# Transformer layer with self-attention, cross-attention and a gated mixture of experts

A Trainium2 kernel in raw Bass, and a series of changes to it. Each change is traced through the code, then its result is given.

The kernel runs four groups of 512 tokens through self-attention (phase 0), cross-attention (phase 1) and an expert feed-forward (phase 2). Most matrix operands are split into a rounded half, usually written by ACT, and a remainder, written by DVE or Pool, and `three` on PE sums three products of the halves. `steps` assigns the attention jobs to numbered slots, and `run` walks the slots of a group, 16 by default, on each engine in the order of that engine's list, with the tail of the previous group and the head of the next one overlapped. The eight PSUM tensors are shared: in phase 0 `A1` holds a value projection in `A1[:, 0:D]` and, near the turn of a group, transposed parts of the next group's tokens in `A1[:, D:2 * D]`. Counted semaphores, whose targets are mostly computed by `nth`, `xte` and `xpe`, order the engines.

## The inputs

The reference program's inputs, by name, type and shape:

~~~text
x: float32 [16, 128, 256]
ctx_1024: float32 [16, 128, 256]
mask_1x1xSxS2_bk0: bool [1, 1, 128, 128]
L0_attn_W_Q: float32 [16, 64, 256]
L0_attn_b_Q: float32 [16, 64]
L0_attn_W_K: float32 [16, 64, 256]
L0_attn_b_K: float32 [16, 64]
L0_attn_W_V: float32 [16, 64, 256]
L0_attn_b_V: float32 [16, 64]
L0_attn_W_O: float32 [16, 256, 64]
L0_attn_b_O: float32 [256]
L0_xattn_Wq: float32 [256, 256]
L0_xattn_bq: float32 [256]
L0_xattn_Wk: float32 [256, 256]
L0_xattn_bk: float32 [256]
L0_xattn_Wv: float32 [256, 256]
L0_xattn_bv: float32 [256]
L0_xattn_Wo: float32 [256, 256]
L0_xattn_bo: float32 [256]
L0_ffn_gate_w: float32 [8, 256]
L0_ffn_gate_b: float32 [8]
L0_ffn_rms_w: float32 [8]
L0_ffn_w1: float32 [8, 256, 512]
L0_ffn_b1: float32 [8, 512]
L0_ffn_w2: float32 [8, 512, 256]
L0_ffn_b2: float32 [8, 256]
~~~

## The kernel

This version passes the check below. Parts that the changes do not touch are left out, as marked.

~~~python
from collections import namedtuple
from contextlib import ExitStack
import concourse.bass as bass
from concourse import mybir
F32 = mybir.dt.float32
F32R = mybir.dt.float32r
U8 = mybir.dt.uint8
ALU = mybir.AluOpType
ACT = mybir.ActivationFunctionType
AX = mybir.AxisListType
P = 128
D = 256
KD = D // P
GROUPS = 4
TILES = 4
GT = TILES * P
QUADS = 16
PERIOD = QUADS
HEADS = 16
DH1, DH2 = 64, 16
CHUNKS1 = HEADS * DH1 // P
EXPERTS, HID = 8, 512
MCH = EXPERTS * HID // P
PIECE = 512
N1, N2 = 16, 4
LN_EPS = 1e-5
F32_EPS = 1.1920928955078125e-07
MASKED = -2.0 ** 60
# ... lines 29 to 31 left out
NBIAS = BK2 + 2
Count = namedtuple("Count", "credit per")
def nth(count, ph, g, i):
    return count.credit + GROUPS * sum(count.per[:ph]) + g * count.per[ph] + i + 1
SLOT = Count(0, (16, 16, 0))
SLOT_F1 = Count(1, (16, 16, 0))
OUT = Count(0, (16, 8, 0))
OUT_F1 = Count(1, (16, 8, 0))
PART = Count(0, (16, 0, 0))
SPLIT = Count(0, (16, 2, 0))
# ... lines 42 to 44 left out
QK = Count(0, (16, 4, 0))
QK_F1 = Count(1, (16, 4, 0))
KHALF = Count(0, (8, 0, 0))
VJ = Count(0, (16, 2, 0))
VJ_F1 = Count(1, (16, 2, 0))
OPROJ = Count(2, (8, 2, 0))
GRP = Count(0, (1, 1, 1))
GRP_F1 = Count(1, (1, 1, 1))
CTX = Count(0, (0, 1, 0))
MSTEP = Count(0, (0, 0, MCH))
MSTEP_F2 = Count(2, (0, 0, MCH))
MSTEP_F4 = Count(4, (0, 0, MCH))
def xte(ph, g, k):
    return (g if ph == 1 else g + GROUPS if ph == 2 else 0) * KD + k + 1
def xpe(ph, g, i):
    return (g - 1 if ph == 0 else GROUPS - 1) * 4 + i + 1
LNST = Count(0, (TILES, TILES, TILES))
KQ_IN = 9 * 16
STAGED = 2 * 16
def build(nc, x, ctxT, mask, pieces, gateT, biases, rows, out):
    with ExitStack() as ctx:
        def sb(name, shape, dt):
            return ctx.enter_context(nc.sbuf_tensor(name, shape, dt))
        def bank(name):
            return ctx.enter_context(nc.psum_tensor(name, [P, 512], F32))
        def sem(name):
            return ctx.enter_context(nc.semaphore(name))
        arena = sb("arena", [P, MCH * 2 * PIECE], F32R)
        work = (N1 + N2) * 2 * PIECE
        def piece(i, lo, k, a, b):
            at = i * 2 * PIECE + lo * PIECE + k * 256
            return arena[:, at + a:at + b]
        def region(cols):
            nonlocal work
            at = work
            work += cols
            return arena[:, at:at + cols]
        V = region(4096).rearrange("p (r t h s c) -> p r t h s c", r=2, t=TILES, h=4, s=2)
        K = region(4096).rearrange("p (r s b h c) -> p r s b h c", r=2, s=2, b=TILES, h=2)
        Q = region(2048).rearrange("p (r s c) -> p r s c", r=2, s=2)
        AT = region(2048).rearrange("p (r s c) -> p r s c", r=2, s=2)
# ... lines 86 to 88 left out
        KEYS = (N1 + N2) * 2 * PIECE + 4096
        KP = arena[:, KEYS:KEYS + 2048].rearrange("p (r s c) -> p r s c", r=2, s=2)
        KS = arena[0:96, 4096:12288].rearrange("p (r u h t) -> p r u h t", r=2, u=4, h=2)
        QS = arena[0:96, 12288:16384].rearrange("p (r u t) -> p r u t", r=2, u=4)
        PT = sb("PT", [P, 2, 2, 512], F32R)
        XT = sb("XT", [P, 2, KD, GT], F32R)
        CT = [sb("CT", [P, 2, KD, GT], F32R)[:, :, :, :],
              arena[:, KEYS + 2048:KEYS + 4096].rearrange("p (s k t) -> p s k t", s=2, k=KD)]
        XA = arena[:, 8192:10240].rearrange("p (s k t) -> p s k t", s=2, k=KD)
# ... lines 98 to 127 left out
        stage = nc.dram_tensor("stage", (2, 2, 2, P, GT), F32, kind="Internal").ap()
        A0, A1, S0, S1, T, O, Y0, Y1 = (bank(n) for n in ("A0", "A1", "S0", "S1", "T", "O", "Y0", "Y1"))
        S, Y = (S0, S1), (Y0, Y1)
        H = (S0, S1, A0, A1)
# ... lines 132 to 177 left out
        xt_hi = sem("xt_hi")
        xt_lo = sem("xt_lo")
        c_hi = sem("c_hi")
        c_lo = sem("c_lo")
# ... lines 182 to 208 left out
        LGV = 12
        XT_AT = 3
        SCORES = (7, 11)
        BOTH = (0, 1)
# ... lines 213 to 215 left out
        V1 = ({9: (0, BOTH), 10: (1, BOTH)},
              {12: (0, (0,)), 13: (0, (1,)), 14: (1, (0,)), 15: (1, (1,))})
        XT1 = ((3, 4), (2, 3))
        ALL = tuple(range(TILES))
        STATS1 = ({0: ALL}, {-6: ALL[:2], -5: ALL[2:]})
        AGGR1 = (0, -4)
        NORM1 = ({1: ALL}, {-1: ALL[:2], 0: ALL[2:]})
        NORM_PARTED = {-3: ALL[:2], -2: ALL[2:]}
        PARTS_AT = -1
        RESIDUAL1 = (QUADS + 6, QUADS + 1)
        CROSS = ((0, 1), (0, 0), (1, 0), (1, 1))
        def opening(g):
            return isinstance(g, int) and g == 0
        def parted(ph, g):
            return ph == 0 and not opening(g) or ph == 1 and opening(g)
        def tokens_t(ph, g):
            if ph == 0:
                return XT if g % 2 else CT[0]
            return XA if ph == 1 and opening(g) else XT
        def steps(name, ph, g, v, lag=0):
            v -= lag
            if name == "quad":
                q = v - SCORES[ph]
                return [(q,)] if 0 <= q < QUADS else []
            if name in ("qk", "v"):
                if ph == 0:
                    j = v - XT_AT - 1
                    return [(j, BOTH)] if 0 <= j < 16 else []
                jobs = (QK1 if name == "qk" else V1)[g > 0]
                return [jobs[v]] if v in jobs else []
            if name in ("qk_out", "v_out"):
                return [(j,) for j, halves in steps(name.split("_")[0], ph, g, v - 1) if 1 in halves]
            if name == "proj":
                q = v - SCORES[ph]
                if ph == 0:
                    return [(q // 2, (2 * (q % 2), 2 * (q % 2) + 1))] if 0 <= q < QUADS else []
                return {8: [(0, (0, 1))], 9: [(0, (2, 3))], 16: [(1, (0, 1))],
                        17: [(1, (2, 3))]}.get(q, [])
            if name in ("residual", "bias"):
                at = QUADS - 1 if ph == 0 else RESIDUAL1[g == GROUPS - 1]
                if name == "residual":
                    return [()] if v - SCORES[ph] == at else []
                part = v - SCORES[ph] - at - ((2, 0)[g == GROUPS - 1] if ph == 1 else 1)
                return [(part,)] if 0 <= part < 2 else []
            ahead = ph == 2 or ph == 1 and g > 0
            if name in ("xp", "xp_out"):
                part = v - PARTS_AT - (name == "xp_out")
                return [(part,)] if parted(ph, g) and 0 <= part < 4 else []
            if parted(ph, g) and name in ("stats", "norm", "aggr"):
                tiles = {"stats": STATS1[1], "norm": NORM_PARTED, "aggr": {AGGR1[1]: None}}[name]
                return [] if v not in tiles else [()] if name == "aggr" else [(tiles[v],)]
            if parted(ph, g) and name[:2] == "xt":
                return []
            if name in ("stats", "norm"):
                tiles = (STATS1 if name == "stats" else NORM1)[ahead]
                return [(tiles[v],)] if v in tiles else []
            if name == "aggr":
                return [()] if v == AGGR1[ahead] else []
            if name in ("xt0", "xt1"):
                k = int(name[2])
                return [()] if v == (XT1[g > 0][k] if ph == 1 else XT_AT + k) else []
            if name in ("xt0_out", "xt1_out"):
                return steps(name[:3], ph, g, v - (ph == 1 and g > 0))
            if name == "ctx":
                return [(g + 1, v - 11)] if ph == 1 and g + 1 < GROUPS and 11 <= v < 15 else []
            raise ValueError(name)
        def run(order, does, ph, g, earlier, slots=PERIOD, later=()):
            for n in range(slots):
                kind = earlier[0][0] if earlier and n < TURN else min(ph, 1)
                if ph == 0 and opening(g) and n < SCORES[0]:
                    kind = -1
                for name, what, lags in order[kind]:
                    for p, gg, v in [(*e, n + (i + 1) * PERIOD) for i, e in reversed([*enumerate(earlier)])] \
                            + [(ph, g, n)] + [(*e, n - PERIOD) for e in later]:
                        if p < 2 or name in ("stats", "aggr", "norm", "xt0", "xt1"):
                            for args in steps(what, p, gg, v, lags[min(p, 1)]):
                                does[name](p, gg, *args)
                if name_extra := does.get("slot"):
# ... lines 294 to 304 left out
        DRAIN = 20
        TURN = 8
        LEAD = 4
        def v2(g, lo, job):
            return V2[g % 2][:, lo, 2 * job:2 * job + 2, :, :].rearrange(
                "p t u (h c) -> p (t u) h c", h=4)[:, :, 0:4:3, :]
        def bank1(g, i):
            return (A0, A1)[(i + (g == 0)) % 2]
        def v2_raw(g, job):
            return bank1(g, 4 + job)[:, :].rearrange("p (u h c) -> p u h c", h=2, c=DH2)
        def w_order(i):
            return WEIGHTS.index(i) + 1
        def w_piece(j):
            return WEIGHTS[j]
        def weight_ready(eng, j):
            i = WEIGHTS[j]
            if i in BY_DVE:
                eng.wait_ge(w_split, BY_DVE.index(i) + 1)
            else:
                eng.wait_ge(w_low, BY_POOL.index(i) + 1)
        def weight_slots(g, n):
            return {(0, 0): (1,), (0, 1): (0,), (0, 2): (2,), (0, 4): (4,), (0, 5): (5, 6), (0, 6): (8, 3),
                    (0, 7): (9, 10), (0, 8): (7,), (0, 9): (12,), (0, 10): (13,), (0, 11): (14,),
                    (0, 12): (11,), (0, 14): (15,), (1, 4): (16,), (1, 6): (17,), (1, 8): (18,),
                    (1, 10): (19,)}.get((g, n), ())
        WEIGHTS = [i for g in range(2) for n in range(PERIOD) for i in weight_slots(g, n)]
        LOW_BY_DVE = {(0, 0): (1,), (0, 2): (0, 2), (0, 5): (4,), (0, 7): (8,), (0, 10): (12,), (1, 5): (16,)}
        BY_DVE = [i for slot in LOW_BY_DVE.values() for i in slot]
        BY_POOL = [i for i in WEIGHTS if i not in BY_DVE]
        def bank_qk(ph, g, job):
            if ph == 0:
                return {1: S1, 3: Y1}.get(job, A0) if opening(g) else A0
            return bank1(g, job)
        def bank_v(g, job):
            return {1: O, 2: T}.get(job, A1) if opening(g) else A1
        PE_ORDER = (
            (("scores", "quad", (0, 0)), ("proj", "proj", (4, 6)),
             ("pv", "quad", (2, 5)), ("transpose", "quad", (1, 3)), ("xp", "xp", (0, 0)),
             ("v", "v", (0, 0)), ("qk", "qk", (0, 0))),
            (("pv", "quad", (2, 5)), ("scores", "quad", (0, 0)), ("proj", "proj", (4, 6)),
             ("xt1", "xt1", (0, 0)), ("v", "v", (0, 0)), ("qk", "qk", (0, 0)),
             ("xt0", "xt0", (0, 0)), ("transpose", "quad", (1, 3))),
            (("xt1", "xt1", (0, 0)), ("qk", "qk", (0, 0)), ("v", "v", (0, 0)), ("xt0", "xt0", (0, 0))))
        ACT_ORDER = (
            (("probs", "quad", (2, 4)), ("xp", "xp_out", (0, 0)), ("v", "v_out", (0, 0)),
             ("qk", "qk_out", (0, 0)), ("exp", "quad", (0, 1)), ("out", "quad", (2, 5))),
            (("probs", "quad", (2, 4)), ("exp", "quad", (0, 1)), ("out", "quad", (2, 5)),
             ("xt1", "xt1_out", (0, 0)), ("v", "v_out", (0, 0)), ("qk", "qk_out", (0, 0)),
             ("xt0", "xt0_out", (0, 0))),
            (("xt1", "xt1_out", (0, 0)), ("qk", "qk_out", (0, 0)), ("v", "v_out", (0, 0)),
             ("xt0", "xt0_out", (0, 0))))
        DVE_ORDER = (
            (("inverse", "quad", (1, 2)), ("out", "quad", (3, 5)), ("probs", "quad", (2, 4)),
             ("max", "quad", (0, 0)), ("residual", "residual", (4, 6)),
             ("v", "v_out", (0, 0)), ("xp", "xp_out", (0, 0)), ("qk", "qk_out", (0, 0)), ("stats", "stats", (0, 0)),
             ("aggr", "aggr", (0, 0)), ("norm", "norm", (0, 0))),
            (("inverse", "quad", (1, 2)), ("probs", "quad", (2, 4)), ("out", "quad", (3, 5)),
             ("max", "quad", (0, 0)), ("xt1", "xt1_out", (0, 0)), ("v", "v_out", (0, 0)),
             ("qk", "qk_out", (0, 0)), ("xt0", "xt0_out", (0, 0)), ("stats", "stats", (0, 0)),
             ("aggr", "aggr", (0, 0)), ("norm", "norm", (0, 0)), ("residual", "residual", (4, 6))),
            (("xt1", "xt1_out", (0, 0)), ("qk", "qk_out", (0, 0)), ("v", "v_out", (0, 0)),
             ("stats", "stats", (0, 0)), ("aggr", "aggr", (0, 0)), ("norm", "norm", (0, 0)),
             ("xt0", "xt0_out", (0, 0))))
        POOL_ORDER = (
            (("normalise", "quad", (1, 2)), ("out_hi", "quad", (3, 5)), ("out_low", "quad", (3, 6)),
             ("bias", "bias", (4, 6)), ("aggr", "aggr", (0, 0)),
             ("ctx", "ctx", (0, 0))),
            (("normalise", "quad", (1, 2)), ("out_hi", "quad", (3, 5)), ("out_low", "quad", (3, 6)),
             ("bias", "bias", (4, 6)), ("aggr", "aggr", (0, 0)),
             ("ctx", "ctx", (0, 0))),
            (("aggr", "aggr", (0, 0)),))
        block = ctx.enter_context(nc.Block())
        @block.sync
        def _(sp):
            def tokens(g):
                sp.dma_start(xs[:, TILES * g:TILES * (g + 1), :], x[g]).then_inc(x_in[g > 0], 16)
            def context(g):
                sp.dma_start(craw[:, :].rearrange("p (k t) -> p k t", k=KD),
                             ctxT[g]).then_inc(c_in, 16)
# ... lines 384 to 393 left out
            def experts(g):
                for j in range(4):
                    if isinstance(g, int):
                        weight_ready(sp, N1 + N2 - 4 + j)
                    else:
                        sp.wait_ge(e_split, g * 4 + j - 3)
                    sp.dma_start(wst[:, j, :], pieces[N1 + N2 + g * 4 + j]).then_inc(w_in[j], 16)
# ... lines 401 to 447 left out
        def _(pe):
            def three(acc, lhs, rhs, first=True, last=True, shared=False):
                for i, (a, b) in enumerate(((0, 0), (0, 1), (1, 0))):
                    mm = pe.matmul(acc, lhs[a], rhs[b], start=first and i == 0,
                                   stop=last and i == 2, skip_group_check=shared)
                return mm
            def tokens_done(ph, g, k):
                if parted(ph, g):
                    pe.wait_ge(xp_lo, xpe(ph, g, 3))
                else:
                    pe.wait_ge(xt_lo, xte(ph, g, k))
            def bank_free(g, i):
                if g > 0 and i == 0:
                    pe.wait_ge(v_lo, nth(VJ_F1, 1, g - 1, g == 1))
                elif g == 0 and i == 0:
                    pe.wait_ge(v_lo, nth(VJ_F1, 0, GROUPS - 1, 15))
                    pe.wait_ge(xp_lo, xpe(1, g, 3))
                elif g == 0 and i == 1:
                    pe.wait_ge(qk_lo, nth(QK_F1, 0, GROUPS - 1, 15))
                elif g > 0 and i < 3:
                    pe.wait_ge(xt_lo, xte(1, g, i - 1))
                else:
                    pe.wait_ge(qk_lo, nth(QK_F1, 1, g, i - 2))
            def project_qk(ph, g, job, halves):
                if ph == 0:
                    c, is_k = job // 2, (job + 1) % 2
                    i, col, src, bank = 4 * (c // 2) + is_k, (c % 2) * P, tokens_t(ph, g), bank_qk(ph, g, job)
                    if not (opening(g) and job in (0, 1, 3)):
                        pe.wait_ge(qk_lo, nth(QK_F1, ph, g, job - 2 if opening(g) and job == 2 else job - 1))
# ... lines 477 to 480 left out
                else:
                    c, is_k = CROSS[job]
                    i, col, src, bank = N1 + is_k, c * P, CT[g % 2] if is_k else tokens_t(1, g), bank1(g, job)
                    if 0 in halves:
                        bank_free(g, job)
# ... lines 486 to 489 left out
                weight_ready(pe, w_order(i) - 1)
                for k in halves:
                    mm = three(bank[:, :], [piece(i, s, k, col, col + P) for s in (0, 1)],
                               [src[:, s, k, :] for s in (0, 1)], k == 0, k == KD - 1)
                if 1 in halves:
                    mm.then_inc(qk_ps, 1)
            def project_v(ph, g, job, halves):
                if ph == 0:
                    if not (opening(g) and job < 3):
                        pe.wait_ge(v_lo, nth(VJ_F1, ph, g, 0 if opening(g) and job == 3 else job - 1))
                    if job == 0:
                        tokens_done(ph, g, KD - 1)
                    if job == 15:
                        pe.wait_ge(xp_lo, xpe(0, g + 1, 3))
                    i, src, bank = 4 * (job // 4) + 2, tokens_t(ph, g), bank_v(g, job)
                    tiles = [(job % 4, 0)]
                else:
                    if 0 in halves:
                        bank_free(g, 4 + job)
                    pe.wait_ge(c_lo, nth(CTX, 1, g, 0))
                    i, src, bank = N1 + 2, CT[g % 2], bank1(g, 4 + job)
                    tiles = [(2 * job + h, h * D) for h in halves]
                weight_ready(pe, w_order(i) - 1)
                for t, to in tiles:
                    for k in range(KD):
                        mm = three(bank[:, to:to + D],
                                   [src[:, s, k, t * P:(t + 1) * P] for s in (0, 1)],
                                   [piece(i, s, k, 0, D) for s in (0, 1)],
                                   k == 0, k == KD - 1)
                if 1 in halves:
                    mm.then_inc(v_ps, 1)
            def scores(ph, g, n):
                c = n // 2
# ... lines 523 to 546 left out
            def transpose_probs(ph, g, n):
                pe.wait_ge(normed, nth(SLOT, ph, g, n))
                pe.wait_ge(pt_lo, nth(SLOT_F1, ph, g, n - 1))
                if ph == 0 and opening(g) and n == 0:
                    pe.wait_ge(v_lo, nth(VJ_F1, ph, g, 2))
                for u in range(4):
                    mm = pe.transpose(T[:, u * P:(u + 1) * P], probs[:, n % 4, u * P:(u + 1) * P],
                                      ident[:, :])
                mm.then_inc(pt_ps, 1)
            def probs_v(ph, g, n):
                c = n // 2
                pe.wait_ge(pt_lo, nth(SLOT_F1, ph, g, n))
                if ph == 0 or n % 2 == 0:
                    pe.wait_ge(o_sum, nth(OUT_F1, ph, g, (n if ph == 0 else n // 2) - 1))
                if ph == 0:
                    cp = c // 2
                    if n % 4 < 2:
                        pe.wait_ge(v_lo, nth(VJ_F1, ph, g, 4 * cp + 2 * (n % 2) + 1))
                    for u in range(4):
                        b, h = 2 * (n % 2) + u // 2, u % 2
# ... lines 567 to 573 left out
                else:
                    if n < 2:
                        pe.wait_ge(v_lo, nth(VJ_F1, ph, g, n))
                    for u in range(4):
                        b, h = 2 * (n % 2) + u // 2, u % 2
# ... lines 579 to 583 left out
            def project_out(ph, g, c, tiles):
# ... lines 585 to 601 left out
                if tiles[-1] == TILES - 1:
                    mm.then_inc(oproj, 1)
            def transpose_tokens(ph, g, banks, free, halves=range(KD)):
                pe.wait_ge(ln_x, nth(GRP, ph, g, 0))
                for k in halves:
                    if free[k]:
                        pe.wait_ge(*free[k])
                    for t in range(TILES):
                        mm = pe.transpose(banks[k][:, t * P:(t + 1) * P], xn[:, t, k * P:(k + 1) * P],
                                          ident[:, :])
                    mm.then_inc(xt_ps, 1)
            def transpose_part(ph, g, i):
                pe.wait_ge(ln_x, nth(GRP, ph, g, 0))
                pe.wait_ge(v_lo, nth(VJ_F1, 0, g - 1 if ph == 0 else GROUPS - 1, 10 + i))
                pe.wait_ge(xp_lo, xpe(ph, g, i - 1))
                for j in range(2):
                    t, k = i // 2 * 2 + j, i % 2
                    mm = pe.transpose(A1[:, D + j * P:D + (j + 1) * P], xn[:, t, k * P:(k + 1) * P],
                                      ident[:, :])
                mm.then_inc(xp_ps, 1)
            def transpose_group(ph, g, k):
                if ph == 0 and opening(g):
                    free = (None, None)
                elif ph == 1 and g > 0:
                    free = ((v_lo, nth(VJ_F1, 1, g - 1, g > 1)), (qk_lo, nth(QK_F1, 1, g, 0)))
                else:
                    free = ((v_lo, nth(VJ_F1, ph, g, -1)), (qk_lo, nth(QK_F1, ph, g, -1)))
                transpose_tokens(ph, g, (A1, A0), free, (k,))
            def keep_busy(count):
                for _ in range(count):
                    pe.matmul(S0[:, :].rearrange("p (u c) -> p u c", u=4), ones[:, :],
                              ones[:, :].unsqueeze(1).to_broadcast([P, 4, P]), start=True, stop=True)
            def sum_b2(ph, g, n):
                if ph == 0 and opening(g) and n == 5:
                    pe.wait_ge(b2_split, 2)
                    for i in range(2):
                        mm = pe.matmul(Y0[:, 0:D], ones[0:EXPERTS, :], b2half[:, i, :], start=i == 0, stop=i == 1)
                    mm.then_inc(b2_ps, 1)
# ... lines 640 to 642 left out
            attentions(pe, PE_ORDER, {
                "slot": sum_b2,
                "scores": scores, "transpose": transpose_probs, "pv": probs_v, "proj": project_out,
                "qk": project_qk, "v": project_v,
                "xp": transpose_part,
                "xt0": lambda ph, g: transpose_group(ph, g, 0),
                "xt1": lambda ph, g: transpose_group(ph, g, 1)})
            def up(g, m):
                pe.wait_ge(act_done, nth(MSTEP_F4, 2, g, m - 4))
                if m == 0:
                    pe.wait_ge(xt_lo, xte(2, g, KD - 1))
                pe.wait_ge(e_split, m + 1)
                for k in range(KD):
                    mm = three(H[m % 4][:, :], [arena[:, m * 2 * PIECE + s * PIECE + k * P:
                                                      m * 2 * PIECE + s * PIECE + (k + 1) * P]
                                                for s in (0, 1)],
                               [XT[:, s, k, :] for s in (0, 1)], k == 0, k == KD - 1)
                mm.then_inc(f1_ps, 1)
            def down(g, m):
# ... lines 662 to 670 left out
            def logits(g):
                pe.wait_ge(xt_lo, xte(2, g, KD - 1))
                for t in range(TILES):
                    for i, (k, s) in enumerate(((0, 0), (0, 1), (1, 0), (1, 1))):
                        mm = pe.matmul(T[:, t * 2 * EXPERTS:(t + 1) * 2 * EXPERTS],
                                       XT[:, s, k, t * P:(t + 1) * P],
                                       gate[:, k, :, :].rearrange("p s e -> p (s e)"),
                                       start=i == 0, stop=i == 3)
# ... lines 679 to 694 left out
        def _(act):
            act.dma_start(bias[:, :], biases).then_inc(b_in, 16)
            act.dma_start(rowc[:, :], rows[0:1, 0:2 * D + 2 * EXPERTS].to_broadcast(
                [P, 2 * D + 2 * EXPERTS])).then_inc(b_in, 16)
            at = 2 * D + 2 * EXPERTS
            act.dma_start(b2raw[:, :], rows[0:1, at:at + EXPERTS * D].rearrange("o (e d) -> (o e) d", e=EXPERTS)
                          ).then_inc(b2_in, 16)
            act.dma_start(msk[:, :], mask).then_inc(b_in, 16)
            act.dma_start(gst[:, :], gateT).then_inc(b_in, 16)
            def tokens_hi(ph, g, banks, halves=range(KD)):
                for k in halves:
                    act.wait_ge(xt_ps, xte(ph, g, k))
                    act.activation(tokens_t(ph, g)[:, 0, k, :], banks[k][:, :], ACT.Copy).then_inc(xt_hi, 1)
            def part_hi(ph, g, i):
                cols, k = slice(i // 2 * D, i // 2 * D + D), i % 2
                act.wait_ge(xp_ps, xpe(ph, g, i))
                act.wait_ge(v_ps, nth(VJ, 0, g - 1 if ph == 0 else GROUPS - 1, 11 + i))
                if ph == 0 and g >= 2:
                    act.wait_ge(qk_ps, nth(QK, 0, g - 2, 15))
                    act.wait_ge(v_ps, nth(VJ, 0, g - 2, 15))
                if ph == 1:
                    act.wait_ge(qk_ps, nth(QK, 0, GROUPS - 1, 11))
                act.activation(tokens_t(ph, g)[:, 0, k, cols], A1[:, D:2 * D], ACT.Copy).then_inc(xp_hi, 1)
            def weight_hi(i):
                j = w_order(i) - 1
                act.wait_ge(w_in[j % 4], 16 * (j // 4 + 1))
                scale = (DH1 ** -0.5 if i < N1 and i % 4 == 0 else DH2 ** -0.5 if i == N1 else 1.0)
                act.activation(arena[:, i * 2 * PIECE:i * 2 * PIECE + PIECE], wst[:, j % 4, :], ACT.Copy,
                               scale=scale).then_inc(w_hi, 1)
            def qk_evac(ph, g, job):
# ... lines 725 to 750 left out
            def v_evac(ph, g, job):
                act.wait_ge(v_ps, nth(VJ, ph, g, job))
                if ph == 0:
                    cp, t = job // 4, job % 4
                    if t == 0 and (cp > 1 or not opening(g)):
                        act.wait_ge(pv_ps, nth(SLOT_F2, ph, g, 4 * (cp - 1) - 1))
                    act.activation(V[:, cp % 2, t, :, 0, :], bank_v(g, job)[:, 0:256].rearrange("p (h c) -> p h c", h=4),
                                   ACT.Copy).then_inc(v_hi, 1)
                else:
                    if g < 2:
                        act.wait_ge(v_zero, 4 + 2 * g)
                    else:
                        act.wait_ge(pv_ps, nth(SLOT_F2, ph, g - 2, QUADS - 1))
                    act.activation(v2(g, 0, job), v2_raw(g, job), ACT.Copy).then_inc(v_hi, 1)
            def xt_evac(ph, g, k):
                tokens_hi(ph, g, (A1, A0), (k,))
            def exp_probs(ph, g, n):
                act.wait_ge(maxed, nth(SLOT, ph, g, n))
                act.wait_ge(pt_ps, nth(SLOT_F4, ph, g, n - 4))
                for u in range(4):
                    last = act.activation(probs[:, n % 4, u * P:(u + 1) * P],
                                          S[n % 2][:, u * P:(u + 1) * P], ACT.Exp,
                                          bias=nm[:, n % 4, u:u + 1], accum_out=rsum[:, n % 4, u:u + 1])
                last.then_inc(exped, 1)
            def probs_hi(ph, g, n):
                act.wait_ge(pt_ps, nth(SLOT_F4, ph, g, n))
                act.wait_ge(pv_ps, nth(SLOT_F2, ph, g, n - 2))
                act.activation(PT[:, n % 2, 0, :], T[:, :], ACT.Copy).then_inc(pt_hi, 1)
            def out_first(ph, g, n):
                c = n // 2
                if ph == 0:
                    act.wait_ge(pv_ps, nth(SLOT_F2, ph, g, n))
                    act.activation(opart[DH1:P, :], O[DH1:P, :], ACT.Copy).then_inc(o_part, 1)
                elif n % 4 == 3:
                    r, at = c // 4, 32 * (c % 4)
# ... lines 786 to 789 left out
            def expert_hi(m):
                at = m * 2 * PIECE
                act.wait_ge(w_in[m % 4], 16 * ((N1 + N2 + m) // 4 + 1))
                act.activation(arena[:, at:at + PIECE], wst[:, m % 4, :], ACT.Copy).then_inc(e_hi, 1)
            def weights(ph, g, n):
                if ph == 2 and DRAIN - LEAD <= n < DRAIN:
# ... lines 796 to 798 left out
                if ph == 0:
                    for i in weight_slots(g, n):
                        weight_hi(i)
                    if opening(g) and n == 6:
                        act.wait_ge(b2_ps, 1)
                        act.activation(b2sum[:, :], Y0[:, 0:D], ACT.Copy).then_inc(b2_sum, 1)
                    if opening(g) and n == 15:
                        act.activation(gate[:, :, 0, :], gst[:, :].rearrange("p (k e) -> p k e", k=KD),
                                       ACT.Copy).then_inc(g_hi, 1)
            attentions(act, ACT_ORDER, {
                "exp": exp_probs, "probs": probs_hi, "out": out_first, "qk": qk_evac, "v": v_evac,
                "xp": part_hi,
                "xt0": lambda ph, g: xt_evac(ph, g, 0), "xt1": lambda ph, g: xt_evac(ph, g, 1),
                "slot": weights})
            def experts(g):
                last = isinstance(g, int) and g == GROUPS - 1
                for m in range(MCH):
                    act.wait_ge(f1_ps, nth(MSTEP, 2, g, m))
                    act.wait_ge(h_lo, nth(MSTEP_F4, 2, g, m - 4))
                    act.activation(probs[:, m % 4, :], H[m % 4][:, :], ACT.Gelu,
                                   bias=bias[:, B1 + m:B1 + m + 1]).then_inc(act_done, 1)
                    act.wait_ge(act_done, nth(MSTEP_F4, 2, g, m))
                    act.wait_ge(f2_ps, nth(MSTEP_F2, 2, g, m - 2))
                    act.activation(PT[:, m % 2, 0, :], probs[:, m % 4, :], ACT.Copy).then_inc(h_hi, 1)
                    if isinstance(g, int) and g == 0 and m + LEAD < MCH:
                        expert_hi(m + LEAD)
# ... lines 825 to 834 left out
        def _(dve):
            def sub_lo(out_, src, hi, sem_):
                dve.tensor_tensor(out_, src, hi.bitcast(F32), ALU.subtract).then_inc(sem_, 1)
            def ln_stats(ph, g, t):
                tile_ = (g * TILES + t)
                dve.bn_stats(st[:, t, :], xs[:, tile_, :] if isinstance(tile_, int) else
                             xs[:, bass.ds(tile_, 1), :].rearrange("p a d -> p (a d)")
                             ).then_inc(ln_stat, 1)
            def ln_finish(ph, g):
                dve.wait_ge(ln_stat, nth(LNST, ph, g, TILES - 1))
                dve.sem_inc(dve_gate, 1)
                for t in range(TILES):
                    last = dve.bn_aggr(mv[:, t, :], st[:, t, :])
                last.then_inc(ln_aggr, 1)
                dve.wait_ge(ln_aggr, nth(GRP, ph, g, 0))
                dve.tensor_scalar(ve[:, :], mv[:, :, 1], LN_EPS, None, ALU.add).then_inc(ln_var, 1)
            def ln_apply(ph, g, tiles):
                dve.wait_ge(ln_rstd, nth(GRP, ph, g, 0))
                if ph == 0 and g > 1 or ph == 1 and g < 2:
                    dve.wait_ge(xp_ps, xpe(ph, g, -1) if parted(ph, g) else xpe(1, 0, 3))
                elif not (ph == 0 and g == 0):
                    dve.wait_ge(xt_ps, xte(0, 0, KD - 1) if ph == 0 else xte(ph, g, -1))
                for t in tiles:
                    tile_ = g * TILES + t
                    src = xs[:, tile_, :] if isinstance(tile_, int) else \
                        xs[:, bass.ds(tile_, 1), :].rearrange("p a d -> p (a d)")
                    last = dve.tensor_scalar(xn[:, t, :], src, mv[:, t, 0:1], rstd[:, t:t + 1],
                                             ALU.subtract, ALU.mult)
                if tiles[-1] == TILES - 1:
                    last.then_inc(ln_x, 1)
            def tokens_lo(ph, g, banks, halves=range(KD)):
                for k in halves:
                    dve.wait_ge(xt_hi, xte(ph, g, k))
                    to = tokens_t(ph, g)
                    last = dve.tensor_tensor(to[:, 1, k, :], banks[k][:, :], to[:, 0, k, :].bitcast(F32),
                                             ALU.subtract)
                    last.then_inc(xt_lo, 1)
            def part_lo(ph, g, i):
                cols, k, to = slice(i // 2 * D, i // 2 * D + D), i % 2, tokens_t(ph, g)
                dve.wait_ge(xp_hi, xpe(ph, g, i))
                sub_lo(to[:, 1, k, cols], A1[:, D:2 * D], to[:, 0, k, cols], xp_lo)
            def weight_lo(i):
                dve.wait_ge(w_hi, w_order(i))
                scale = (DH1 ** -0.5 if i < N1 and i % 4 == 0 else DH2 ** -0.5 if i == N1 else 1.0)
                at = i * 2 * PIECE
                dve.scalar_tensor_tensor(arena[:, at + PIECE:at + 2 * PIECE],
                                         wst[:, (w_order(i) - 1) % 4, :], scale,
                                         arena[:, at:at + PIECE].bitcast(F32), ALU.mult,
                                         ALU.subtract).then_inc(w_split, 1)
# ... lines 884 to 910 left out
            def v_low(ph, g, job):
                dve.wait_ge(v_hi, nth(VJ, ph, g, job))
                if ph == 0:
                    r, t = job // 4 % 2, job % 4
                    sub_lo(V[:, r, t, :, 1, :], bank_v(g, job)[:, 0:256].rearrange("p (h c) -> p h c", h=4),
                           V[:, r, t, :, 0, :], v_lo)
                else:
                    sub_lo(v2(g, 1, job), v2_raw(g, job), v2(g, 0, job), v_lo)
            def constants():
                dve.wait_ge(b_in, 64)
                dve.wait_ge(ready, 2)
                dve.tensor_scalar(dropped[:, :], msk[:, :], 0.0, MASKED, ALU.is_equal, ALU.mult)
                dve.tensor_copy(identr[:, :], ident[:, :]).then_inc(ready_v, 1)
            dve.memset(mhalf[:, :], -0.5).then_inc(ready_v, 1)
            def row_max(ph, g, n):
                dve.wait_ge(scores_ps, nth(SLOT, ph, g, n))
                s3 = S[n % 2][:, :].rearrange("p (u c) -> p u c", u=4)
                dve.tensor_reduce(nm[:, n % 4, :], s3, axis=AX.X, op=ALU.max, negate=True
                                  ).then_inc(maxed, 1)
            def row_inverse(ph, g, n):
                dve.wait_ge(exped, nth(SLOT_F2, ph, g, n))
                dve.reciprocal(rinv[:, n % 4, :], rsum[:, n % 4, :]).then_inc(inverted, 1)
            def probs_low(ph, g, n):
                dve.wait_ge(pt_hi, nth(SLOT, ph, g, n))
                sub_lo(PT[:, n % 2, 1, :], T[:, :], PT[:, n % 2, 0, :], pt_lo)
# ... lines 936 to 954 left out
            def add_residual(ph, g):
                dve.wait_ge(oproj, nth(OPROJ, ph, g, OPROJ.per[ph] - 1))
                for j in range(2):
                    at = g * TILES + 2 * j
                    dst = xs[:, bass.ds(at, 2), :] if not isinstance(at, int) else xs[:, at:at + 2, :]
                    last = dve.tensor_tensor(dst, Y[j][:, :].rearrange("p (t d) -> p t d", t=2), dst,
                                             ALU.add)
                last.then_inc(y_read, 1)
            def stats(ph, g, tiles):
                if ph == 0:
                    dve.wait_ge(x_in[not (isinstance(g, int) and g == 0)],
# ... lines 966 to 971 left out
            def xt_low(ph, g, k):
                tokens_lo(ph, g, (A1, A0), (k,))
            def expert_lo(m):
                at = m * 2 * PIECE
                dve.wait_ge(e_hi, m + 1)
                sub_lo(arena[:, at + PIECE:at + 2 * PIECE], wst[:, m % 4, :], arena[:, at:at + PIECE],
                       e_split)
# ... lines 979 to 997 left out
                def after(n):
                    dve.wait_ge(lg_v, g * LGV + n)
                def l3(i):
                    return lg[:, i, :].rearrange("p (t e) -> p t e", t=TILES)
                def row(i):
                    return rowc[:, 2 * D + i * EXPERTS:2 * D + (i + 1) * EXPERTS].unsqueeze(1) \
                        .to_broadcast([P, TILES, EXPERTS])
                def col(i):
                    return gs[:, i, :].unsqueeze(2).to_broadcast([P, TILES, EXPERTS])
# ... lines 1007 to 1098 left out
        def _(pool):
# ... lines 1100 to 1108 left out
            def split_b2():
                pool.wait_ge(b2_in, 16)
                pool.tensor_copy(b2half[:, 0, :], b2raw[:, :]).then_inc(b2_split, 1)
                pool.wait_ge(b2_split, 1)
                pool.tensor_tensor(b2half[:, 1, :], b2raw[:, :], b2half[:, 0, :].bitcast(F32),
                                   ALU.subtract).then_inc(b2_split, 1)
            def weight_low(i):
                raw = wst[:, (w_order(i) - 1) % 4, :]
                at = i * 2 * PIECE
                pool.wait_ge(w_hi, w_order(i))
                pool.tensor_tensor(arena[:, at + PIECE:at + 2 * PIECE], raw,
                                   arena[:, at:at + PIECE].bitcast(F32), ALU.subtract).then_inc(w_low, 1)
            def inv_sqrt(ph, g):
                if ph == 0 and isinstance(g, int) and g == 0:
                    pool.wait_ge(ready_v, 1)
                pool.wait_ge(ln_var, nth(GRP, ph, g, 0))
                pool.tensor_tensor(rstd[:, :], ve[:, :], mhalf[:, :], ALU.pow).then_inc(ln_rstd, 1)
            def normalise(ph, g, n):
                pool.wait_ge(inverted, nth(SLOT, ph, g, n))
                p3 = probs[:, n % 4, :].rearrange("p (u c) -> p u c", u=4)
                pool.tensor_tensor(p3, p3, rinv[:, n % 4, :].unsqueeze(2).to_broadcast([P, 4, P]),
                                   ALU.mult).then_inc(normed, 1)
            def out_split(ph, g, n):
                if ph == 0:
                    return n, AT[:, n // 2 % 2, :, (n % 2) * 256:(n % 2 + 1) * 256], oraw[:, n % 2, 0:256]
                return n // 8, AT[:, n // 8, :, :], oraw[:, n // 8, :]
            def out_hi(ph, g, n):
                if ph == 0 or n % 8 == 7:
# ... lines 1137 to 1140 left out
                    pool.sem_inc(pool_gate, 1)
                    pool.tensor_copy(to[:, 0, :], raw).then_inc(o_hi, 1)
            def out_low(ph, g, n):
                if ph == 0 or n % 8 == 7:
                    i, to, raw = out_split(ph, g, n)
                    pool.wait_ge(o_hi, nth(SPLIT, ph, g, i))
                    pool.tensor_tensor(to[:, 1, :], raw, to[:, 0, :].bitcast(F32),
                                       ALU.subtract).then_inc(o_lo, 1)
            def out_bias(ph, g, part):
# ... lines 1150 to 1156 left out
                if part == 1:
                    add.then_inc(x_ready, 1)
            def split_context(ph, g, to, part):
                k = part % 2
                raw, hi, lo = (craw[:, k * GT:(k + 1) * GT], CT[to % 2][:, 0, k, :],
                               CT[to % 2][:, 1, k, :])
                if part == 0:
                    pool.wait_ge(c_in, nth(CTX, 1, to, 0) * 16)
                    if to == 0:
                        pool.wait_ge(qk_ps, nth(QK, 0, GROUPS - 2, 15))
                        pool.wait_ge(v_ps, nth(VJ, 0, GROUPS - 2, 15))
                    if to == 1:
                        pool.wait_ge(scores_ps, nth(SLOT, 0, GROUPS - 1, QUADS - 1))
                    if to > 1:
                        pool.wait_ge(qk_ps, nth(QK, 1, to - 2, 3))
                        pool.wait_ge(v_ps, nth(VJ, 1, to - 2, 1))
                if part < 2:
                    rounded = pool.tensor_copy(hi, raw)
# ... lines 1175 to 1177 left out
                if part == 2:
                    pool.wait_ge(c_hi, nth(CTX, 1, to, 0))
                rest = pool.tensor_tensor(lo, raw, hi.bitcast(F32), ALU.subtract)
                if part == 3:
# ... lines 1182 to 1213 left out
            def inv_rms(g):
                pool.wait_ge(lg_v, g * LGV + 4)
                pool.tensor_tensor(gs[:, 2, :], gs[:, 1, :], mhalf[:, :], ALU.pow).then_inc(lg_pow, 1)
# ... lines 1217 to 1222 left out
_OUT = (16, 128, 256)
def kernel(**inputs):
# ... lines 1225 to 1228 left out
    def halves(w):
        n = w.shape[1] // 256
        return w.reshape(2, P, n, 256).transpose(2, 1, 0, 3).reshape(n, P, PIECE)
# ... lines 1232 to 1239 left out
    biases = np.concatenate(
        [f["L0_attn_b_Q"].reshape(8, P).T, f["L0_attn_b_K"].reshape(8, P).T, bv1]
        + [f["L0_xattn_bq"].reshape(2, P).T]
        + [np.tile(f["L0_xattn_bv"].reshape(8, 32).T, (4, 1))] + [f["L0_ffn_b1"].reshape(MCH, P).T]
# ... lines 1244 to 1252 left out
    for name, a in (("x", x), ("ctxT", ctxT), ("mask", mask), ("pieces", pieces), ("gateT", gateT),
# ... lines 1254 to 1256 left out
        args.append(nc.dram_tensor("in_" + name, a.shape, mybir.dt.from_np(a.dtype),
                                   kind="ExternalInput").ap())
    args.append(nc.dram_tensor("out_0", (GROUPS, P, TILES, D), F32, kind="ExternalOutput").ap())
# ... lines 1260 to 1263 left out
~~~

## The check

Each version is built for the chip and then run in the instruction-level simulator with its race detector on. The run must end, and the outputs must be finite and agree with the reference within bounds. A version can fail by a data race (a PSUM bank conflict among them), a semaphore race, a deadlock, NaN or inf, wrong values, a read of memory that it has not written, or a refusal by the build. The simulator fills memory that was never written with NaN and refuses most reads of bytes that still belong to an earlier tile.

## Change 1, to the kernel above

~~~diff
--- before.py
+++ after.py
@@ -339,8 +339,8 @@
             return {1: O, 2: T}.get(job, A1) if opening(g) else A1
         PE_ORDER = (
             (("scores", "quad", (0, 0)), ("proj", "proj", (4, 6)),
-             ("pv", "quad", (2, 5)), ("transpose", "quad", (1, 3)), ("xp", "xp", (0, 0)),
-             ("v", "v", (0, 0)), ("qk", "qk", (0, 0))),
+             ("pv", "quad", (2, 5)), ("transpose", "quad", (1, 3)), ("v", "v", (0, 0)),
+             ("qk", "qk", (0, 0)), ("xp", "xp", (0, 0))),
             (("pv", "quad", (2, 5)), ("scores", "quad", (0, 0)), ("proj", "proj", (4, 6)),
              ("xt1", "xt1", (0, 0)), ("v", "v", (0, 0)), ("qk", "qk", (0, 0)),
              ("xt0", "xt0", (0, 0)), ("transpose", "quad", (1, 3))),
~~~

In the first list of `PE_ORDER`, `xp` moves from before `v` and `qk` to after them, so each slot issues `project_v` and `project_qk` before `transpose_part`. Two things are to be checked: whether `project_v` cannot write `A1` while `part_hi` or `part_lo` still reads the previous part there, and whether `transpose_part` cannot write `A1` while `v_evac` or `v_low` still reads the job just issued.

`steps` puts `xp` part i at v = i - 1 and phase 0 `v` job j at v = j + 4. With `PERIOD` 16, part i of a group shares a PE slot with job 11 + i of the group before. The new list issues job 11, part 0, job 12, part 1. Job 12 waits for `v_lo` up to `job - 1`, which is `v_low` of job 11. `DVE_ORDER` puts `xp` after `v`, so `part_lo` 0 follows that `v_low`, and its `xp_lo` is first awaited by part 1, now behind job 12.

`part_lo` 0 can thus read `A1[:, D:2 * D]` while job 12 writes `A1[:, 0:D]`. `part_hi` 0 is covered, since ACT runs it before `v_evac` 11. The columns are disjoint, but the Trainium skill's page "PSUM — Partial Sum Buffer" counts collisions by bank and quadrant, and both accesses span 128 partitions.

At the second place, `v_evac` 11 stands behind `part_hi` 0, which waits for `xp_ps`, and `v_low` 11 waits for `v_hi`. Part 0 is therefore written before either reads. The race is job 12 against `part_lo` 0.

Verdict: it fails with a data race.

Result: the version failed with a data race.

~~~text
PsumBankConflict: PSUM bank conflict (core 0): PE WRITE(A1) and the earlier DVE READ(A1) both use PSUM bank 1, partitions 0-31, and nothing orders them: the earlier instruction is DVE instruction #109 and engine PE is only synchronized with DVE instructions through #108. Two engines may not access one 2048-byte PSUM bank within the same 32-partition quadrant at the same time, reads included and whether or not their bytes overlap (here partitions 0-127 on DVE and 0-127 on PE): the bank is one single-ported RAM per partition and the hardware does not arbitrate. On trn2 the NEFF runs to completion and NRT reports TRAINIUM_NC_ERROR_TYPE_PSUM_COLLISION (NRT_EXEC_COMPLETED_WITH_ERR, code 1004), a colliding read can return corrupted data and a colliding Activation or DVE write is mostly dropped; measured for every pairing of a PE write, an Activation read or write and a DVE read or write in one block, clean across quadrants and across banks. Order the two with a semaphore wait, or put them on different banks. (neuron-cc's scheduler fences such pairs, in a pass concourse does not run; Tile serializes the accesses to each PSUM bank.)
[cut]
~~~

## Change 2, to the kernel above

~~~diff
--- before.py
+++ after.py
@@ -356,8 +356,8 @@
         DVE_ORDER = (
             (("inverse", "quad", (1, 2)), ("out", "quad", (3, 5)), ("probs", "quad", (2, 4)),
              ("max", "quad", (0, 0)), ("residual", "residual", (4, 6)),
-             ("v", "v_out", (0, 0)), ("xp", "xp_out", (0, 0)), ("qk", "qk_out", (0, 0)), ("stats", "stats", (0, 0)),
-             ("aggr", "aggr", (0, 0)), ("norm", "norm", (0, 0))),
+             ("v", "v_out", (0, 0)), ("qk", "qk_out", (0, 0)), ("stats", "stats", (0, 0)),
+             ("aggr", "aggr", (0, 0)), ("norm", "norm", (0, 0)), ("xp", "xp_out", (0, 0))),
             (("inverse", "quad", (1, 2)), ("probs", "quad", (2, 4)), ("out", "quad", (3, 5)),
              ("max", "quad", (0, 0)), ("xt1", "xt1_out", (0, 0)), ("v", "v_out", (0, 0)),
              ("qk", "qk_out", (0, 0)), ("xt0", "xt0_out", (0, 0)), ("stats", "stats", (0, 0)),
~~~

In the first list of `DVE_ORDER`, `xp` moves to the end, so `part_lo` runs after `qk`, `stats`, `aggr` and `norm` of its slot. Two things are to be checked: whether nothing now ahead of `part_lo` waits on PE work that is itself held by `xp_lo`, and whether `A1[:, D:2 * D]` keeps its part, with no other engine on the bank, until the later `part_lo` has read it.

`part_lo` i runs in slot i, for i from 0 to 3. Parted groups have `stats` at v = -6 and -5, `aggr` at -4 and `norm` at -3 and -2, which are slots 10 to 14. Of the names moved ahead, only `qk` has work in slots 0 to 3: job 11 + i of the previous group. PE issues that job in the slot before, after part i and ahead of part i + 1, the first PE work to wait for `xp_lo` of part i. For part 3 that waiter is `project_v` job 15, in slot 3, while `qk` job 14 is issued in slot 2. No circle closes.

In the bank, `transpose_part` i + 1 waits for `xp_lo` of part i, and job 12 + i is issued behind it. Job 15 waits for `xpe(0, g + 1, 3)`. The Trainium skill's page "TensorE: Matmul & The Clock Gate" says matmuls start in program order.

On ACT, `v_evac` 11 + i is over, because `v_low` 11 + i waits for its `v_hi` ahead of `part_lo`. `part_hi` i + 1 needs `xp_ps` of the next part. DVE has the bank alone.

Verdict: it passes the check.

Result: the version passed the check.

## Change 3, to the kernel above

~~~diff
--- before.py
+++ after.py
@@ -273,9 +273,9 @@
                 return [()] if v == AGGR1[ahead] else []
             if name in ("xt0", "xt1"):
                 k = int(name[2])
-                return [()] if v == (XT1[g > 0][k] if ph == 1 else XT_AT + k) else []
+                return [()] if v == (XT_AT + k if ph == 0 else XT1[ahead][k]) else []
             if name in ("xt0_out", "xt1_out"):
-                return steps(name[:3], ph, g, v - (ph == 1 and g > 0))
+                return steps(name[:3], ph, g, v - ahead)
             if name == "ctx":
                 return [(g + 1, v - 11)] if ph == 1 and g + 1 < GROUPS and 11 <= v < 15 else []
             raise ValueError(name)
~~~

`steps` now picks the `xt0` and `xt1` slots and the lag of their evacuation by `ahead`, which gives phase 2 slots 2 and 3 and a one-slot lag. Two things are to be checked: whether `A1`, `A0` and `XT` are free of phase 1 uses at the earlier transposes, and whether every engine still issues both halves in an order whose `ln_x`, `xt_ps` and `xt_hi` waits can be met.

`ahead` is already set above these lines as `ph == 2 or ph == 1 and g > 0`. Phase 0 keeps `XT_AT + k`, and phase 1 keeps its slots and lag. In phase 2 the PE transposes move from slots 3 and 4 to 2 and 3, while the one-slot lag leaves evacuation in slots 3 and 4.

For `A1`, `transpose_group` waits for `v_lo` at 1 + 4 * 18 = 73, and for `A0` for `qk_lo` at 1 + 4 * 20 = 81: every job of both phases. `A0` last held `v` job 0 of group 3, covered because `xt0` with its 73 precedes `xt1` on PE. `XT` was last read by `project_qk`; those matmuls complete before the transposes that raise `xt_ps`, on which `tokens_hi` waits.

The last `v` job ends in slot 15, and `v_out` and the final `norm` fall in slot 0, two slots before `xt0`. `ln_apply` waits for `xt_ps` 8, reached by phase 1 group 3. PE then raises `xt_ps` to 9 and 10, and ACT and DVE take `xt0` in slot 3 and `xt1` in slot 4, in that order. Every wait is met by earlier work.

Verdict: it passes the check.

Result: the version passed the check.

## Change 4, to the kernel above

~~~diff
--- before.py
+++ after.py
@@ -708,7 +708,6 @@
             def part_hi(ph, g, i):
                 cols, k = slice(i // 2 * D, i // 2 * D + D), i % 2
                 act.wait_ge(xp_ps, xpe(ph, g, i))
-                act.wait_ge(v_ps, nth(VJ, 0, g - 1 if ph == 0 else GROUPS - 1, 11 + i))
                 if ph == 0 and g >= 2:
                     act.wait_ge(qk_ps, nth(QK, 0, g - 2, 15))
                     act.wait_ge(v_ps, nth(VJ, 0, g - 2, 15))
~~~

`part_hi` no longer waits on `v_ps` for job `11 + i` before it copies `A1[:, D:2 * D]`. Two things are to be checked: whether `project_v` of that job, writing `A1[:, 0:D]`, may run during the copy without a conflict in the bank, and whether `part_lo`, which waits only on `xp_hi`, may likewise read `A1` without a conflict with that write.

In slot 15 of group 0, PE issues `transpose_part` part 0 of group 1 and then `project_v` job 11, since `xp` stands before `v` in the list. Both target `A1`: the part in `A1[:, D:2 * D]`, the job in `A1[:, 0:D]` with two `three` calls, six matmuls. Job 11 waits for `v_lo` of job 10, which part 0 has already awaited, and for nothing that `part_hi` raises.

`part_hi` 0 is now held only by `xp_ps` at 1, since its further waits need `g >= 2` or `ph == 1`. The last transpose of part 0 raises that count, and job 11 starts right behind it. ACT then copies from the bank on 128 partitions while PE writes the same bank on 128 partitions. Disjoint columns do not separate them, because each bank serves one engine at a time.

`part_lo` 0 stands behind `v_low` 11 on DVE. That waits for `v_hi` 12, and `v_evac` 11 waits for `v_ps` 12, so job 11 is complete before `part_lo` reads. The second place holds; the collision is job 11 against `part_hi` 0.

Verdict: it fails with a data race.

Result: the version failed with a data race.

~~~text
PsumBankConflict: PSUM bank conflict (core 0): Activation READ(A1) and the earlier PE WRITE(A1) both use PSUM bank 1, partitions 0-31, and nothing orders them: the earlier instruction is PE instruction #347 and engine Activation is only synchronized with PE instructions through #341. Two engines may not access one 2048-byte PSUM bank within the same 32-partition quadrant at the same time, reads included and whether or not their bytes overlap (here partitions 0-127 on PE and 0-127 on Activation): the bank is one single-ported RAM per partition and the hardware does not arbitrate. On trn2 the NEFF runs to completion and NRT reports TRAINIUM_NC_ERROR_TYPE_PSUM_COLLISION (NRT_EXEC_COMPLETED_WITH_ERR, code 1004), a colliding read can return corrupted data and a colliding Activation or DVE write is mostly dropped; measured for every pairing of a PE write, an Activation read or write and a DVE read or write in one block, clean across quadrants and across banks. Order the two with a semaphore wait, or put them on different banks. (neuron-cc's scheduler fences such pairs, in a pass concourse does not run; Tile serializes the accesses to each PSUM bank.)
[cut]
~~~

## Change 5, to the kernel above

~~~diff
--- before.py
+++ after.py
@@ -346,8 +346,9 @@
              ("xt0", "xt0", (0, 0)), ("transpose", "quad", (1, 3))),
             (("xt1", "xt1", (0, 0)), ("qk", "qk", (0, 0)), ("v", "v", (0, 0)), ("xt0", "xt0", (0, 0))))
         ACT_ORDER = (
-            (("probs", "quad", (2, 4)), ("xp", "xp_out", (0, 0)), ("v", "v_out", (0, 0)),
-             ("qk", "qk_out", (0, 0)), ("exp", "quad", (0, 1)), ("out", "quad", (2, 5))),
+            (("probs", "quad", (2, 4)), ("v", "v_out", (0, 0)),
+             ("qk", "qk_out", (0, 0)), ("exp", "quad", (0, 1)), ("out", "quad", (2, 5)),
+             ("xp", "xp_out", (0, 0))),
             (("probs", "quad", (2, 4)), ("exp", "quad", (0, 1)), ("out", "quad", (2, 5)),
              ("xt1", "xt1_out", (0, 0)), ("v", "v_out", (0, 0)), ("qk", "qk_out", (0, 0)),
              ("xt0", "xt0_out", (0, 0))),
~~~

In the first list of `ACT_ORDER`, `xp` moves from second place to last, so `part_hi` runs after `v_evac`, `qk_evac`, `exp_probs` and `out_first` of its slot. Two things are to be checked: whether `v_low`, released by `v_hi`, and `part_hi` can both read `A1` without a conflict, and whether no wait now ahead of `part_hi` depends on PE or DVE work held by `xp_hi` or `xp_lo`.

In slot 0 of group 1, ACT handles both `v_evac` of group 0's job 11 and `part_hi` 0. The new list gives `v`, `qk`, `exp`, `out`, `xp`. `v_evac` 11 raises `v_hi` to 12, and DVE's `v_low` 11, waiting for exactly that, reads `A1[:, 0:256]`. `part_hi` 0 waits for `xp_ps` 1 and `v_ps` 12, both raised by PE. In between, `exp_probs` waits for `maxed`, but `row_max` precedes `v_low` in `DVE_ORDER`, so that wait does not cover `v_low`.

Nothing keeps ACT's read of `A1[:, D:2 * D]` apart from DVE's read of the other half. The Trainium skill's page "PSUM — Partial Sum Buffer" includes reads against reads in one bank and quadrant, and both span all 128 partitions.

For the second place, job 11 is issued by PE in slot 15. The `scores` and `pv` work behind `exp` and `out` of slot 0 stands ahead of part 1, the first PE work to await `xp_lo` of part 0, and `row_max` stands ahead of `part_lo`. No circle forms. What breaks is `v_low` 11 against `part_hi` 0.

Verdict: it fails with a data race.

Result: the version failed with a data race.

~~~text
PsumBankConflict: PSUM bank conflict (core 0): Activation READ(A1) and the earlier DVE READ(A1) both use PSUM bank 1, partitions 0-31, and nothing orders them: the earlier instruction is DVE instruction #108 and engine Activation is only synchronized with DVE instructions through #107. Two engines may not access one 2048-byte PSUM bank within the same 32-partition quadrant at the same time, reads included and whether or not their bytes overlap (here partitions 0-127 on DVE and 0-127 on Activation): the bank is one single-ported RAM per partition and the hardware does not arbitrate. On trn2 the NEFF runs to completion and NRT reports TRAINIUM_NC_ERROR_TYPE_PSUM_COLLISION (NRT_EXEC_COMPLETED_WITH_ERR, code 1004), a colliding read can return corrupted data and a colliding Activation or DVE write is mostly dropped; measured for every pairing of a PE write, an Activation read or write and a DVE read or write in one block, clean across quadrants and across banks. Order the two with a semaphore wait, or put them on different banks. (neuron-cc's scheduler fences such pairs, in a pass concourse does not run; Tile serializes the accesses to each PSUM bank.)
[cut]
~~~

## Change 6, to the kernel above

~~~diff
--- before.py
+++ after.py
@@ -612,8 +612,10 @@
                     mm.then_inc(xt_ps, 1)
             def transpose_part(ph, g, i):
                 pe.wait_ge(ln_x, nth(GRP, ph, g, 0))
-                pe.wait_ge(v_lo, nth(VJ_F1, 0, g - 1 if ph == 0 else GROUPS - 1, 10 + i))
-                pe.wait_ge(xp_lo, xpe(ph, g, i - 1))
+                if i == 0 and ph == 0 and g == 1:
+                    pe.wait_ge(xt_lo, xte(0, 0, 0))
+                else:
+                    pe.wait_ge(xp_lo, xpe(ph, g, i - 1))
                 for j in range(2):
                     t, k = i // 2 * 2 + j, i % 2
                     mm = pe.transpose(A1[:, D + j * P:D + (j + 1) * P], xn[:, t, k * P:(k + 1) * P],
~~~

`transpose_part` drops its `v_lo` wait; its first part for group 1 in phase 0 waits on `xt_lo` instead, and all others keep `xp_lo`. Two things are to be checked: whether transposes into `A1[:, D:2 * D]` cannot conflict with `v_evac` and `v_low` reading `A1[:, 0:256]`, and whether `xt_lo` and `xp_lo` ensure that the earlier contents of `A1[:, D:2 * D]` have been read.

Part 0 of group 1 is issued in PE slot 15 of group 0, one slot after `project_v` job 10. `v_evac` of job 10 belongs to slot 15 on ACT and reads `A1[:, 0:256]` once `v_ps` reaches 11. Part 0 now waits for `ln_x` and for `xt_lo` at `xte(0, 0, 0)` = 1, which `tokens_lo` raised back in slot 3.

Ahead of it in the slot, `transpose_probs` waits for `pt_lo` of the preceding quad. That reaches back to `probs_hi`, which `ACT_ORDER` places before `v` in slot 15. Job 11, which does wait for `v_lo` of job 10, comes after part 0. So PE can write `A1[:, D:2 * D]` while `v_evac` 10 reads the same bank on all 128 partitions, and `v_low` 10 is exposed likewise.

At the second place, `A1[:, D:2 * D]` last held the transposes that `tokens_lo` read before `xt_lo` became 1, since in phase 0 `project_v` writes only `A1[:, 0:D]` of that bank. Each later part waits for its predecessor, with `xpe(0, g, -1)` = 4 * (g - 1). The contents are safe; the bank is not.

Verdict: it fails with a data race.

Result: the version failed with a data race.

~~~text
PsumBankConflict: PSUM bank conflict (core 0): PE WRITE(A1) and the earlier Activation READ(A1) both use PSUM bank 1, partitions 0-31, and nothing orders them: the earlier instruction is Activation instruction #95 and engine PE is only synchronized with Activation instructions through #94. Two engines may not access one 2048-byte PSUM bank within the same 32-partition quadrant at the same time, reads included and whether or not their bytes overlap (here partitions 0-127 on Activation and 0-127 on PE): the bank is one single-ported RAM per partition and the hardware does not arbitrate. On trn2 the NEFF runs to completion and NRT reports TRAINIUM_NC_ERROR_TYPE_PSUM_COLLISION (NRT_EXEC_COMPLETED_WITH_ERR, code 1004), a colliding read can return corrupted data and a colliding Activation or DVE write is mostly dropped; measured for every pairing of a PE write, an Activation read or write and a DVE read or write in one block, clean across quadrants and across banks. Order the two with a semaphore wait, or put them on different banks. (neuron-cc's scheduler fences such pairs, in a pass concourse does not run; Tile serializes the accesses to each PSUM bank.)
[cut]
~~~
